# A change to a kernel

A Trainium2 kernel in raw Bass. Each change is traced through the code before it is run; then its result is given, and at the end why.

## The inputs

From the reference program:

~~~python
kernel_name = 'mk_decoder_preln_d1_seqx_r4_e7ee21'
~~~

The reference program's inputs, by name, type and shape:

~~~text
x: float32 [4, 1024, 256]
ctx_1024: float32 [4, 77, 256]
mask_BxSxS2_ik0: int32 [4, 1024, 77]
L0_attn_qkv_w: float32 [768, 256]
L0_attn_qkv_b: float32 [768]
L0_attn_out_w: float32 [256, 256]
L0_attn_out_b: float32 [256]
L0_xattn_Wq: float32 [256, 256]
L0_xattn_bq: float32 [256]
L0_xattn_Wk: float32 [256, 256]
L0_xattn_bk: float32 [256]
L0_xattn_Wv: float32 [256, 256]
L0_xattn_bv: float32 [256]
L0_xattn_Wo: float32 [256, 256]
L0_xattn_bo: float32 [256]
L0_ffn_index_b: int32 [512]
L0_ffn_index_t: int32 [512]
L0_ffn_sw1: float32 [128, 256]
L0_ffn_sb1: float32 [128]
L0_ffn_sw2: float32 [128, 256]
L0_ffn_sb2: float32 [128]
L0_ffn_sw3: float32 [256, 128]
L0_ffn_sb3: float32 [256]
L0_ffn_s_ln_g: float32 [128]
L0_ffn_s_ln_b: float32 [128]
L0_ffn_sg_w: float32 [1, 256]
L0_ffn_sg_b: float32 [1]
L0_ffn_eg_w: float32 [8, 256]
L0_ffn_eg_b: float32 [8]
L0_ffn_exp_bias: float32 [8]
L0_ffn_ew1: float32 [8, 128, 256]
L0_ffn_eb1: float32 [8, 128]
L0_ffn_ew2: float32 [8, 128, 256]
L0_ffn_eb2: float32 [8, 128]
L0_ffn_ew3: float32 [8, 256, 128]
L0_ffn_eb3: float32 [8, 256]
L0_ffn_sel_ln_g: float32 [128]
L0_ffn_sel_ln_b: float32 [128]
~~~

## The kernel

This version passes the check below. Parts that the changes do not touch are left out, as marked.

~~~python
from collections import namedtuple
from contextlib import ExitStack
import concourse.bass as bass
from concourse import mybir
F32 = mybir.dt.float32
BF16 = mybir.dt.bfloat16
I32 = mybir.dt.int32
U32 = mybir.dt.uint32
ALU = mybir.AluOpType
ACT = mybir.ActivationFunctionType
P = 128
NB, S, D = 4, 1024, 256
TPB = S // P
NT = NB * TPB
CH = D // P
NH, HD = 16, 16
HC = NH // CH
HV = HD + 1
RG = 4
KX = 77
HF = 128
NE = 8
MT = 512 // P
# ... lines 24 to 26 left out
LOW = 1e30
XSCALE = 1.0 / 16.0
GT = 4
NG = NT // GT
GW = GT * P
AHEAD = 8
# ... lines 33 to 38 stand in the diff
NMG = -(-NBLK // UB)
# ... lines 40 to 45 left out
BIAS_ROWS = 64 + NE
BW = D + 2
BASE_AT = -(-(NT + NBLK) * P * D // BW)
NOWHERE = 2 * NB * S
def wait(eng, sem, value):
    if value > 0:
        eng.wait_ge(sem, value)
def decoder_block(nc, A):
    ctx = ExitStack()
    with ctx:
        def sb(name, shape, dt=F32):
            return ctx.enter_context(nc.sbuf_tensor(name, shape, dt))
        def sem(name):
            return ctx.enter_context(nc.semaphore(name))
# ... lines 60 to 65 stand in the diff
        iota8 = sb("iota8", [P, NE])
# ... lines 67 to 69 left out
        w_qkv = sb("w_qkv", [P, CH, 3 * D])
# ... lines 71 to 89 left out
        y_bias = sb("y_bias", [P, D])
# ... lines 91 to 98 stand in the diff
        b_gate = sb("b_gate", [P, NE + 1])
# ... lines 100 to 106 left out
        xbias = sb("xbias", [P, 2, GT, KX])
# ... lines 108 to 118 left out
        rr = sb("rr", [P, NS, 3])
# ... lines 120 to 142 stand in the diff
        def kt(slot, ch):
            return arena[:, slot, ch * GW:(ch + 1) * GW]
        def qall(slot, ch):
            return arena[:, slot, (CH + ch) * GW:(CH + ch + 1) * GW]
# ... lines 147 to 149 left out
        def qpair(slot, ch):
            k = 2 * CH + 2 * ch
            return arena[:, slot, k * GW:(k + 2) * GW].rearrange("p (s n) -> p s n", s=2)
# ... lines 153 to 159 left out
                                  for n in range(4))
# ... lines 161 to 167 stand in the diff
        th = in_s[:, 512:1024]
        z_t = in_s[:, 1024:2048].rearrange("p (s n) -> p s n", s=2)
# ... lines 170 to 186 left out
        empty = sb("empty", [P, BW])
        token_u = sb("token_u", [P, NBLK], U32)
        ones16 = sb("ones16", [P, P], BF16)
        causal16 = sb("causal16", [P, P], BF16)
# ... lines 191 to 197 stand in the diff
        place = sb("place", [P, MT, NE])
# ... lines 199 to 208 stand in the diff
        m_r = sb("m_r", [P, NMG, GT])
# ... lines 210 to 232 left out
        mix = sb("mix", [P, MT, 2])
# ... lines 234 to 241 stand in the diff
        x_first = [sem(f"x_first{h}") for h in range(2)]
        x_in = [None] + [sem(f"x_in{g}") for g in range(1, NG)]
        rden_in = [sem(f"rden_in{j}") for j in range(GT)]
        mask_in = [sem(f"mask_in{g}") for g in range(2)]
        rows_stored = [sem(f"rows_stored{g}") for g in range(NG)]
        out_stored = sem("out_stored")
        (t1_done, qk_done, v_done, s_done, ktr_done, st_done, t2_done, sc_done, num_done, den_done, ptr_done,
         out_done, px_done, prep_pe, t3_done, x1_done, x12_done, ztr_done, y_done) = (
# ... lines 250 to 258 stand in the diff
            sem(f"dve_{n}") for n in ("x1", "x2", "stat", "mv", "s_masked", "qk", "qkc", "ksum", "state",
                                      "v", "max", "nmx", "attn", "den", "rden", "rsum", "xmask", "prep",
                                      "init", "first_stat", "mv_first", "u", "z", "zstat", "zmv", "out"))
        (init_pool, s_pooled, ve_ready, rr_ready, nr_ready, h2_ready, x_biased, xbias_ready,
         first_chain, zve_ready, zr_ready, x2_biased, wide_ready) = (
            sem(f"pool_{n}") for n in ("init", "s", "ve", "rr", "nr", "h2", "x_biased", "xbias",
# ... lines 265 to 269 left out
        (idx_ready, cols_ready, g_stat, g_agg, logit_ready, gate_chain, onehot_ready, pair_ready,
         rank_read, slot_ready, block_ready, mu_ready, mz_ready, mstat_done, mzmv_ready, mzn_ready, ys_ready, gsh_ready,
         ga_ready, meta_ready, token_ready) = (
            sem(f"dve_g_{n}") for n in ("idx", "cols", "stat", "agg", "logit", "gate", "onehot", "pair",
                                        "rank_read", "slot", "block", "mu", "mz", "mstat", "mzmv", "mzn", "ys", "gsh",
                                        "ga", "meta", "token"))
        h3_pooled, g_ve, g_nr, hg_ready, mve_ready, mr_ready = (
            sem(f"pool_g_{n}") for n in ("h3", "ve", "nr", "hg", "mve", "mr"))
        zeroed, placed = sem("zeroed"), sem("placed")
        hs_loaded = [sem(f"hs_loaded{k}") for k in range(NMG)]
        gathered = sem("gathered")
        emptied, based = sem("emptied"), sem("based")
        base_loaded = [sem(f"base_loaded{k}") for k in range(NMG)]
        scattered = sem("scattered")
        expert_ready = sem("expert_ready")
        we_odd_in = [sem(f"we_odd_in{k}") for k in range(2)]
        x_v = A["x"].rearrange("(g j p) d -> g p j d", p=P, j=GT)
        mask_v = A["mask"].rearrange("(g j p) k -> g p j k", p=P, j=NT // 2)
        out_v = A["out"].rearrange("(g j p) d -> g p j d", p=P, j=GT)
        rows = A["rows"].rearrange("n (a d) -> (n a) d", a=2)[0:NT * P, :]
# ... lines 290 to 293 left out
        n_base = NB * S * 2 * D // BW
        to_base = A["rows"].rearrange("n d -> (n d)")[0:n_base * BW].rearrange("(n d) -> n d", d=BW)
        base_v = to_base[BASE_AT:BASE_AT + NBLK * P, :].rearrange("(b p) d -> p b d", p=P)
# ... lines 297 to 302 stand in the diff
            return 0 <= t < NT
# ... lines 304 to 326 left out
        def rows_of(n, half):
            first = (size(n) + 1) // 2
# ... lines 329 to 331 left out
        def v_place(t):
            return bank[2][:, D:2 * D] if t else bank[0][:, 0:D]
# ... lines 334 to 338 left out
        def _(sp):
            def load(dst, src, done):
                sp.dma_start(dst, src).then_inc(done, 16)
# ... lines 342 to 350 left out
            for n in (1, 0, 2):
                part = slice(n * D, (n + 1) * D)
# ... lines 353 to 368 left out
            def spread(g):
                sp.wait_ge(rden_ready, g + 1)
                wait(sp, attn_ready, GT * g)
                for j in range(GT):
                    for ch in range(CH):
                        row = 32 * j + HC * ch
                        sp.dma_start(rden_t[:, j, ch * P:(ch + 1) * P],
                                     rden[row:row + HC, :].unsqueeze(1).to_broadcast([HC, HD, P])).then_inc(rden_in[j], 16)
            spread(0)
# ... lines 378 to 384 stand in the diff
                load(be[rows_of, 2 * HF:2 * HF + D], A["be_3"], w_moe_in)
            load(w_gate[:, :, :], chunks("w_gate"), w_moe_in)
            load(b_gate[:, :], wide("b_gate"), w_moe_in)
            load(b_pick[:, :], wide("b_pick"), w_moe_in)
            load(idx_b[:, :], A["idx_b"], w_moe_in)
            load(idx_t[:, :], A["idx_t"], w_moe_in)
            load(hs_v, empty[:, 0:D].unsqueeze(1).to_broadcast([P, NBLK, D]), zeroed)
            for t in range(NT):
                if t % GT == 1 and t // GT + 1 < NG:
                    spread(t // GT + 1)
                if t == 2 * TPB:
                    load(base_v, empty[:, :].unsqueeze(1).to_broadcast([P, NBLK, BW]), emptied)
                sp.wait_ge(x2_ready, t + 1)
                sp.dma_start(rows_v[t], x[:, t, :]).then_inc(rows_stored[t // GT], 16)
            def store_out(g):
                for lo, hi in ((0, GT),) if g < NG - 1 else ((0, 2), (2, GT)):
                    sp.wait_ge(out_ready, GT * g + hi)
                    sp.dma_start(out_v[g][:, lo:hi, :], x[:, g * GT + lo:g * GT + hi, :]).then_inc(out_stored, 16)
            def load_base(k):
                b = blocks_of(k)
                sp.wait_ge(based, 16 * MT)
# ... lines 406 to 432 left out
        def _(pe):
            def transpose(dst, src):
                return pe.transpose(dst, src, ident[:, :])
# ... lines 436 to 440 left out
            def qk_block(g, blk, dst):
                wait(pe, h1t_ready, GT * (g + 1))
                cb = BLOCKS[blk]
                for ch in range(CH):
                    mm = pe.matmul(dst[:, :], w_qkv[:, ch, cb * P:(cb + 1) * P], h1t[:, g % 3, ch, :],
                                   start=(ch == 0), stop=(ch == CH - 1))
# ... lines 447 to 455 stand in the diff
                wait(pe, qk_ready, 4 * (t // GT) + 2)
# ... lines 457 to 468 stand in the diff
                wait(pe, den_ready, g)
                wait(pe, ktok_ready, GT * g + 1)
                wait(pe, v_ready, GT * g + 2)
                for ch in range(CH):
                    for j in range(GT):
                        mm = pe.matmul(bank[2][32 * j:32 * j + 32, D:D + P], to_heads[:, ch, :],
                                       qkc(g % 2, ch)[:, tok(j)], start=(ch == 0), stop=(ch == CH - 1),
                                       skip_group_check=True)
                mm.then_inc(den_done, 1)
            def from_state(t):
                slot = (t // GT) % 2
# ... lines 480 to 504 stand in the diff
                g = i // GT + 1
                if is_tile(B):
                    wait(pe, h2_ready, B + 1)
                    wait(pe, pt_ready, B)
                    for ch in range(CH):
                        mm = transpose(bank[1][:, ch * P:(ch + 1) * P], h2[:, B % 2, ch * P:(ch + 1) * P])
                    mm.then_inc(t2_done, 1)
# ... lines 512 to 521 stand in the diff
                    qk_block(g, i % GT, bank[0])
# ... lines 523 to 543 left out
                if i == NT - 1:
                    wait(pe, x1_ready, i - 1)
                    wait(pe, qk_ready, 4 * NG)
                    centre_w3(pe)
                if is_tile(M):
                    numerators(M)
                if is_tile(K) and (K + 1) % TPB:
                    wait(pe, ktok_ready, K + 1)
                    wait(pe, x2_ready, i - 3)
                    wait(pe, h1t_ready, min(i + AHEAD + 1, NT))
# ... lines 554 to 560 stand in the diff
                                           start=True, stop=True, skip_group_check=True)
                    mm.then_inc(st_done, 1)
                if is_tile(K) and K % GT == 0:
                    denominators(K // GT)
                if i == 0:
                    pe.wait_ge(prep_act, 7)
                    pe.wait_ge(prep_dve, 5)
                if is_tile(K):
# ... lines 569 to 574 stand in the diff
                if is_tile(M):
                    wait(pe, attn_ready, M + 1)
                    wait(pe, qk_ready, min(4 * NG, 4 * g + i % GT + 1))
# ... lines 578 to 624 left out
            def centre_w3(pe):
                pe.wait_ge(prep_dve, 3)
                pe.matmul(bank[0][:, 0:D], lnb_wide[:, :], w_3[:, :], start=True, stop=False, skip_group_check=True)
                pe.matmul(bank[0][:, D:2 * D], mean128[:, :], w_3c[:, :], start=False, stop=True,
                          skip_group_check=True).then_inc(prep_pe, 1)
# ... lines 630 to 712 left out
            def y_products(pe, n, expert=None, load_expert=None):
# ... lines 714 to 723 left out
                for j in range(size(n)):
# ... lines 725 to 729 left out
                    else:
# ... lines 731 to 734 left out
                        for o in range(2):
                            at = slice(j * P + o * HB, j * P + (o + 1) * HB)
                            pe.matmul(dst[o * HB:(o + 1) * HB, :], z_t[:, n % 2, at], w[o], start=True, stop=False,
                                      skip_group_check=True)
# ... lines 739 to 755 left out
            def route_ranks(pe):
# ... lines 757 to 761 left out
                for m in range(MT - 1):
                    later = onehot16[:, m:m + 1, :].to_broadcast([P, MT - 1 - m, NE])
                    pe.matmul(bank[3][:, (m + 1) * NE:MT * NE], ones16[:, :], later, start=False, stop=False,
                              skip_group_check=True)
                for m in range(MT):
# ... lines 767 to 773 stand in the diff
            for fo in range(CH):
                context(pe, 0, fo)
            pe.wait_ge(ident_xv_in, 16 * 2)
# ... lines 777 to 789 left out
            for t in range(GT, AHEAD - 2):
                wait(pe, h1t_ready, t - 1)
                tr_h1(t, bank[2 + t % 2])
            score_bias(pe)
            for t in range(AHEAD - 2, AHEAD):
                wait(pe, h1t_ready, t - 1)
# ... lines 796 to 802 stand in the diff
# ... lines 803 to 826 left out
        def _(act):
            def copy(dst, src):
                return act.activation(dst, src, ACT.Copy)
            def flat(t):
                return t.rearrange("p c n -> p (c n)")
# ... lines 832 to 835 left out
            def evict_h1(t, src):
# ... lines 837 to 842 stand in the diff
                    wait(act, s_done, GT * (g - 1))
                    act.activation(qpar(g % 2, ch, par), qall(g % 2, ch), ACT.Identity, scale=parity[:, par:par + 1])\
                        .then_inc(qpar_ready, 1)
            def step(act, i):
                K, M, B, F = i, i - 1, i - 3, i + AHEAD
                g, blk = i // GT + 1, i % GT
                if is_tile(M):
# ... lines 850 to 856 stand in the diff
                    copy(flat(h2t[:, B % 2]), bank[1][:, 0:D]).then_inc(h2t_ready, 1)
# ... lines 858 to 866 left out
                if is_tile(K):
                    wait(act, ktr_done, K + 1)
                    wait(act, st_done, updates(K - 1))
                    copy(k_tok[:, K % 2, :], bank[2][:, 0:D]).then_inc(ktok_ready, 1)
                if i == NT - 1:
# ... lines 872 to 877 stand in the diff
                    wait(act, nmx_ready, B + 1)
                    wait(act, ptr_done, B - 1)
                    wait(act, rsum_done, B - 1)
                    act.activation(prob[:, B % 2, :], sc[:, B % 2, :], ACT.Exp, bias=nmx[:, B % 2:B % 2 + 1], scale=XSCALE,
                                   accum_out=psum_[:, B % 2:B % 2 + 1]).then_inc(exp_done, 1)
# ... lines 883 to 922 left out
            def gates(n, half):
# ... lines 924 to 932 left out
                elif is_moe(n):
                    k = UNITS[n][1]
                    own = rows_of(n, half)
# ... lines 936 to 949 left out
            act.dma_start(ident[:, :], A["ident"]).then_inc(ident_xv_in, 16)
# ... lines 951 to 956 stand in the diff
            act.dma_start(w_out[:, :, :], A["w_out"].rearrange("(c p) n -> p c n", p=P)).then_inc(consts_in, 16)
            act.dma_start(b_out[:, :], A["b_out"].partition_broadcast(P)).then_inc(consts_in, 16)
# ... lines 959 to 961 left out
            for t in range(GT):
                act.wait_ge(first_chain, 4 if t < 2 else 8)
                norm_h1(t, nr_first[:, t:t + 1], r_first[:, t:t + 1])
                if t % 2:
# ... lines 966 to 971 stand in the diff
                if t > GT:
                    evict_h1(t - 1, bank[2 + (t - 1) % 2])
                if t == AHEAD - 1:
# ... lines 975 to 981 stand in the diff
# ... lines 982 to 1000 left out
        def _(dve):
# ... lines 1002 to 1011 left out
            def v_evict(t):
                wait(dve, v_done, t + 1)
                wait(dve, num_done, t - 2)
                v_of = vp[:, t % 3].rearrange("p a (q e) -> p a q e", q=4)[:, :, 0:4:3, :]
# ... lines 1016 to 1023 left out
            def by_queries(g, ch):
# ... lines 1025 to 1027 left out
                dve.tensor_tensor(qkc(g % 2, ch), ksum(g % 2, ch), qall(g % 2, ch), ALU.mult).then_inc(qkc_ready, 1)
            def new_state(t):
                u = updates(t)
# ... lines 1031 to 1037 stand in the diff
                    if starts(t):
                        dve.tensor_scalar(now, added[:, :, par, :], own, None, ALU.mult).then_inc(state_ready, 1)
# ... lines 1040 to 1043 left out
            def mask_scores(t, lo=0, hi=RG):
                own = range(on_act(t + 1) - on_act(t), RG)
# ... lines 1046 to 1053 stand in the diff
                g = i // GT + 1
                if is_tile(M):
                    mask_scores(M, 0, 1 if i < NT else RG)
# ... lines 1057 to 1089 left out
                if g < NG:
# ... lines 1091 to 1096 stand in the diff
                    G = i // GT
                    wait(dve, xbias_ready, G - 1)
                    wait(dve, max_done, GT * (G - 1))
# ... lines 1100 to 1116 stand in the diff
                    if i % GT in (1, 2):
# ... lines 1118 to 1120 left out
                if is_tile(M):
                    wait(dve, num_done, M + 1)
                    dve.wait_ge(rden_in[M % GT], 16 * CH * (M // GT + 1))
# ... lines 1124 to 1131 stand in the diff
                    wait(dve, exp_done, B + 1)
# ... lines 1133 to 1325 left out
            def block_rows():
                rows = slice(0, BIAS_ROWS)
# ... lines 1328 to 1364 left out
            for t in range(GT):
                dve.wait_ge(t1_done, t + 1)
                dve.tensor_copy(h1t[:, 0, :, tok(t)], bank[2 + t % 2][:, 0:D].rearrange("p (c n) -> p c n", c=CH))\
                    .then_inc(h1t_ready, 1)
            dve.wait_ge(b_qkv_in, 16 * 3)
# ... lines 1370 to 1376 stand in the diff
            for ch in range(CH):
                sum_keys(0, ch)
# ... lines 1379 to 1385 stand in the diff
            dve.wait_ge(init_dve, 3)
            own = own_wide[:, :].rearrange("p (h v) -> p h v", h=HC)[:, :, HD]
            for ch in range(CH):
                dve.tensor_copy(to_heads[:, ch, HC * ch:HC * (ch + 1)], own).then_inc(init_dve, 1)
# ... lines 1390 to 1426 left out
        def _(pool):
# ... lines 1428 to 1442 left out
            def step(pool, i):
                K, M, X1, X2, L = i, i - 1, i - 2, i - 4, i + AHEAD + 1
                if is_tile(M) and (M + 1) % TPB:
# ... lines 1446 to 1449 left out
                    pool.tensor_tensor(state_wide[:, M % 2, :, :, :],
                                       state[:, M % 3, :, :, :].rearrange("p c s e -> p c (s e)").unsqueeze(2)
                                       .to_broadcast([P, CH, RG, 2 * HD]),
                                       own_pair[:, :].unsqueeze(1).unsqueeze(3).to_broadcast([P, CH, RG, 2 * HD]),
                                       ALU.mult).then_inc(wide_ready, 1)
# ... lines 1455 to 1462 stand in the diff
                    pool.tensor_scalar(ve[:, i, :], mv[:, i, :, 1], LN_EPS, 1.0, ALU.add, ALU.mult).then_inc(ve_ready, 1)
# ... lines 1464 to 1530 left out
            def at(q):
# ... lines 1532 to 1537 left out
            def normalize_gathered():
# ... lines 1539 to 1544 left out
                pool.tensor_tensor(g_nmr[:, :], g_nm[:, :], g_rstd[:, :], ALU.mult).then_inc(g_nr, 1)
# ... lines 1546 to 1552 stand in the diff
            pool.memset(zero1[:, :], 0.0)
            pool.memset(one1[:, :], 1.0)
            pool.memset(empty[:, 0:BW - 1], 0.0)
            pool.memset(empty[:, BW - 1:BW], float(NOWHERE))
# ... lines 1557 to 1563 stand in the diff
            for h in range(2):
# ... lines 1565 to 1571 stand in the diff
                    norm_h3(0)
                if NT <= i < NT + 3:
                    at(i - NT - 1)
# ... lines 1575 to 1577 left out
            for m in range(MT):
                gather(m, g_x2, rows, idx_u, gathered)
                if m == 1:
                    invert_variance(1)
            def place_bases():
                pool.wait_ge(emptied, 16)
                pool.wait_ge(meta_ready, 2)
                for m in range(MT):
                    pool.wait_ge(ga_ready, m + 1)
                    pool.indirect_dma_start(out=to_base, out_offset=bass.IndirectOffsetOnAxis(slot_y[:, m:m + 1], 0),
                                            in_=g_a[:, m, :], in_offset=None).then_inc(based, 16)
# ... lines 1589 to 1598 left out
            for q in range(3, NU + 2):
# ... lines 1600 to 1602 left out
                if q == GATHERED:
                    norm_h3(q + 2)
                    invert_variance(q - 1)
                    pool.wait_ge(slot_ready, 2)
                    pool.wait_ge(zeroed, 16)
                    for m in range(MT):
                        pool.indirect_dma_start(out=to_hs, out_offset=bass.IndirectOffsetOnAxis(slot_u[:, m:m + 1], 0),
                                                in_=hg[:, m, :], in_offset=None).then_inc(placed, 16)
# ... lines 1611 to 1627 left out
def kernel(**inputs):
# ... lines 1629 to 1634 left out
    both = lambda n, axis=1: np.concatenate([a[n + "1"], a[n + "2"]], axis=axis)
    arrays = {
# ... lines 1637 to 1666 left out
        "causal": (p[:, None] <= p[None, :]).astype(np.float32),
        "own_head": (p[:, None] // HD == np.arange(HC * HV)[None, :] // HV).astype(np.float32),
# ... lines 1669 to 1674 stand in the diff
         for k, v in arrays.items()}
    A["rows"] = nc.dram_tensor("rows", (NB * S, 2 * D), F32, kind="Internal").ap()
    A["out"] = nc.dram_tensor("out_0", (NB * S, D), F32, kind="ExternalOutput").ap()
# ... lines 1678 to 1680 left out
~~~

## The check

Each version is built for the chip and then run in the instruction-level simulator with its race detector on. The run must end, and the outputs must be finite and agree with the reference within bounds. A version can fail by a data race, a semaphore race, a deadlock, NaN or inf, wrong values, a read of memory that it has not written, or a refusal by the build. The simulator fills memory that was never written with NaN and refuses most reads of bytes that still belong to an earlier tile.

## Change 1, to the kernel above

~~~diff
--- before.py
+++ after.py
@@ -33,6 +33,7 @@
 BLOCKS = (2, 3, 0, 1)
 NS = NT + 5
 HB = P // 2
+OUT = slice(D, D + P)
 NHALF = 2 * MT + NE - 1
 NBLK = -(-NHALF // 2)
 UB = 3
@@ -60,6 +61,7 @@
         ident = sb("ident", [P, P])
         ident16 = sb("ident16", [P, P], BF16)
         causal = sb("causal", [P, P])
+        allowed = sb("allowed", [P, 3, HB])
         own_wide = sb("own_wide", [P, HC * HV])
         to_heads = sb("to_heads", [P, CH, 32])
         parity = sb("parity", [P, 2])
@@ -91,8 +93,6 @@
         we_12 = sb("we_12", [P, NE, CH, 2 * HF])
         we_3 = sb("we_3", [P, NE, D])
         be = sb("be", [BIAS_ROWS, 2 * HF + D])
-        be_rest = sb("be_rest", [BIAS_ROWS, 2 * HF + D])
-        be_mid = sb("be_mid", [BIAS_ROWS, 2 * HF + D], BF16)
         be_16 = sb("be_16", [BIAS_ROWS, 2 * HF + D], BF16)
         own_expert = sb("own_expert", [BIAS_ROWS, NE])
         w_gate = sb("w_gate", [P, CH, NE + 1])
@@ -120,23 +120,32 @@
         nr = sb("nr", [P, NS, 3])
         h1 = sb("h1", [P, 2, D])
         h1t = sb("h1t", [P, 3, CH, GW])
+        h1r = sb("h1r", [P, 2, CH, P])
+        k1r = sb("k1r", [P, 2, P])
         arena = sb("arena", [P, 3, 4 * CH * GW])
         vp = sb("vp", [P, 3, NH // 2, 2 * 2 * HD])
         k_tok = sb("k_tok", [P, 2, D])
         state = sb("state", [P, 3, CH, 2, HD])
         state_wide = sb("state_wide", [P, 2, CH, RG, 2 * HD])
         own_pair = sb("own_pair", [P, RG])
+        be_rest = state_wide[:, :, :, :, :].rearrange("p s c r e -> p (s c r e)")[0:BIAS_ROWS, :]
         den = sb("den", [P, P])
         rden = sb("rden", [P, P])
         rden_t = sb("rden_t", [P, GT, D])
-        s_t = sb("s_t", [P, RG, 4, P])
+        scored = sb("scored", [P, RG * 4 * P])
+        s_t = scored[:, 0:RG * 3 * P].rearrange("p (r g s n) -> p r g s n", r=RG, g=3, s=2)
         attn_t = sb("attn_t", [P, 2, CH, P])
         h2 = sb("h2", [P, 2, D])
+        be_mid = h2[0:BIAS_ROWS, 0, :].bitcast(BF16)
         h2t = sb("h2t", [P, 2, CH, P])
         sc = sb("sc", [P, 2, KX])
         mx = sb("mx", [P, 2])
         nmx = sb("nmx", [P, 2])
         prob = sb("prob", [P, 2, KX])
+        late = state[:, :, :, :, :].rearrange("p r c s e -> p (r c s e)")
+        over = late[:, 0:NE * 2 * MT].rearrange("p (e k) -> p e k", e=NE)
+        past = late[:, NE * 2 * MT:NE * 2 * (MT + NBLK)].rearrange("p (b e) -> p b e", e=NE)
+        block_oh = prob[:, :, :].rearrange("p s k -> p (s k)")[0:BIAS_ROWS, 0:2 * NBLK * NE].rearrange("p (b e) -> p b e", e=NE)
         psum_ = sb("psum_", [P, 2])
         rsum = sb("rsum", [P, 2])
         prob_t = sb("prob_t", [KX, 2, P])
@@ -161,7 +170,7 @@
         ctx_t, xk_t, xv_t = (prep_[:, 4 * CH * D + n * CH * NB * KX:4 * CH * D + (n + 1) * CH * NB * KX]
                              .rearrange("p (c n) -> p c n", c=CH) for n in range(3))
         in_h = h1t[:, :, :, :].rearrange("p s c n -> p (s c n)")
-        in_s = s_t[:, :, :, :].rearrange("p r a n -> p (r a n)")
+        in_s = scored[:, :]
         h3 = in_h[:, 0:1024].rearrange("p (j d) -> p j d", j=GT)
         h3t = in_h[:, 1024:3072].rearrange("p (s c n) -> p s c n", s=2, c=CH)
         hx = in_s[:, 0:512]
@@ -191,7 +200,6 @@
         one1 = sb("one1", [P, 1])
         iota16 = sb("iota16", [P, 2 * NBLK])
         iota64 = sb("iota64", [P, 2 * MT])
-        over = sb("over", [P, NE, 2 * MT])
         blocks = sb("blocks", [P, NE])
         end_block = sb("end_block", [P, NE])
         base = sb("base", [P, NE])
@@ -199,10 +207,8 @@
         slot_f = sb("slot_f", [P, MT])
         slot_u = sb("slot_u", [P, MT], U32)
         slot_y = sb("slot_y", [P, MT], U32)
-        past = sb("past", [P, 2 * NBLK, NE])
         block_e = sb("block_e", [P, 2 * NBLK])
         block_i = sb("block_i", [P, 2 * NBLK], I32)
-        block_oh = sb("block_oh", [BIAS_ROWS, 2 * NBLK, NE])
         block_sum = sb("block_sum", [BIAS_ROWS, 2 * NBLK])
         block_hot = sb("block_hot", [BIAS_ROWS, 2 * NBLK], BF16)
         m_ve = sb("m_ve", [P, GT])
@@ -234,8 +240,9 @@
         g_zstats = sb("g_zstats", [P, MT, 6])
         g_zmv = sb("g_zmv", [P, MT, 2])
         sbank = [ctx.enter_context(nc.psum_tensor(f"sbank{i}", [P, 512], F32)) for i in range(RG)]
-        bank = [ctx.enter_context(nc.psum_tensor(f"bank{i}", [P, 512], F32)) for i in range(4)]
-        ident_xv_in, consts_in, ones_set = sem("ident_xv_in"), sem("consts_in"), sem("ones_set")
+        banks = ctx.enter_context(nc.psum_tensor("bank", [P, 4, 512], F32))
+        bank = [banks[:, i, :] for i in range(4)]
+        ident_xv_in, consts_in = sem("ident_xv_in"), sem("consts_in")
         b_qkv_in, w_xk_in, w_xq_in, w_xo_in, w_ffn_in, w_moe_in = (
             sem(f"{n}_in") for n in ("b_qkv", "w_xk", "w_xq", "w_xo", "w_ffn", "w_moe"))
         w_qk_in = sem("w_qk_in")
@@ -250,9 +257,9 @@
             sem(f"pe_{n}") for n in ("t1", "qk", "v", "s", "ktr", "st", "t2", "xscore", "num", "den", "ptr",
                                      "out", "px", "prep", "t3", "x1", "x12", "ztr", "y"))
         (s_copied, h1_ready, h1t_ready, ktok_ready, qpar_ready, h2t_ready, exp_done, pt_ready, prep_act,
-          h3_ready, h3t_ready, hx_ready, th_ready) = (
+          h3_ready, h3t_ready, hx_ready, th_ready, turn_ready) = (
             sem(f"act_{n}") for n in ("s", "h1", "h1t", "ktok", "qpar", "h2t", "exp", "pt", "prep",
-                                      "h3", "h3t", "hx", "th"))
+                                      "h3", "h3t", "hx", "th", "turn"))
         (x1_ready, x2_ready, stat_done, mv_ready, s_masked, qk_ready, qkc_ready, ksum_ready, state_ready,
          v_ready, max_done, nmx_ready, attn_ready, den_ready, rden_ready, rsum_done, xmask_ready, prep_dve,
          init_dve, first_stat, mv_first_ready, u_ready, z_ready, zstat_done, zmv_ready, out_ready) = (
@@ -297,6 +304,21 @@
         block = ctx.enter_context(nc.Block())
         def tok(t):
             return slice((t % GT) * P, (t % GT + 1) * P)
+        def part(t, c):
+            first = (t % GT) * P + c * HB
+            return slice(first, first + HB)
+        def side(c):
+            return slice(c * HB, (c + 1) * HB)
+        def turns_h1(t):
+            return t + 1 if t < 2 else 2 * t
+        def turns_k1(t):
+            return min(2 * t + 3, 2 * NT)
+        def turned(ap):
+            return ap.rearrange("p c (k n) -> p c k n", k=2)[:, :, ::-1, :]
+        def region(r):
+            return sbank[r][:, 0:3 * P].rearrange("p (g s n) -> p g s n", g=3, s=2)
+        def numerators_at(ch):
+            return bank[3 - 2 * ch]
         def starts(t):
             return t % TPB == 0
         def is_tile(t):
@@ -378,7 +400,7 @@
             sp.wait_ge(x1_ready, 1)
             load(we_12[:, :, :, :], A["we_12"].rearrange("e (c p) n -> p e c n", p=P), w_moe_in)
             load(we_3[:, :, :], A["we_3"].rearrange("e p n -> p e n"), w_moe_in)
-            sp.wait_ge(init_pool, 1)
+            sp.wait_ge(init_pool, 2)
             for part in range(3):
                 rows_of = slice(32 * part, 32 * part + NE)
                 load(be[rows_of, 0:2 * HF], A["be_12"], w_moe_in)
@@ -447,9 +469,13 @@
                 mm.then_inc(qk_done, 1)
             def values(t):
                 wait(pe, h1t_ready, t + 1)
-                for ch in range(CH):
-                    mm = pe.matmul(v_place(t), h1t[:, (t // GT) % 3, ch, tok(t)], w_qkv[:, ch, 2 * D:3 * D],
-                                   start=(ch == 0), stop=(ch == CH - 1))
+                wait(pe, turn_ready, turns_h1(t))
+                for of in range(CH):
+                    for ch in range(CH):
+                        mm = pe.matmul(v_place(t)[:, of * P:(of + 1) * P],
+                                       h1r[:, t % 2, ch, :] if of else h1t[:, (t // GT) % 3, ch, tok(t)],
+                                       w_qkv[:, ch, 2 * D + of * P:2 * D + (of + 1) * P],
+                                       start=(ch == 0), stop=(ch == CH - 1), skip_group_check=True)
                 mm.then_inc(v_done, 1)
             def scores(t):
                 slot = (t // GT) % 2
@@ -457,12 +483,19 @@
                 wait(pe, qpar_ready, 4 * (t // GT + 1))
                 wait(pe, s_masked, 2 * t)
                 wait(pe, s_copied, 2 * t)
-                for ch in range(CH):
-                    for r in range(RG):
-                        rows = slice(32 * r, 32 * r + 32)
-                        both = sbank[r][:, 2 * ch * P:2 * (ch + 1) * P].rearrange("p (s n) -> p s n", s=2)
-                        mm = pe.matmul(both, kt(slot, ch)[rows, tok(t)], qpair(slot, ch)[rows, :, tok(t)],
-                                       start=True, stop=True)
+                for c in range(2):
+                    for ch in range(CH):
+                        for r in range(RG):
+                            rows = slice(32 * r, 32 * r + 32)
+                            at = side(ch if c == 0 else 1 - ch)
+                            keys = kt(slot, ch)[rows, part(t, c)]
+                            if c == 0:
+                                queries = qpair(slot, ch)[rows, :, tok(t)].rearrange("p s (k n) -> p k s n", k=2)
+                                mm = pe.matmul(region(r)[at, 0:2 + ch:1 + ch, :, :], keys, queries,
+                                               start=True, stop=True, skip_group_check=True)
+                            else:
+                                mm = pe.matmul(region(r)[at, 1 + ch, :, :], keys, qpair(slot, ch)[rows, :, part(t, 1)],
+                                               start=True, stop=True, skip_group_check=True)
                 mm.then_inc(s_done, 1)
             def denominators(g):
                 wait(pe, qkc_ready, 2 * g + 2)
@@ -480,25 +513,34 @@
                 wait(pe, h1t_ready, min(t + 1 + AHEAD + 1, NT))
                 wait(pe, x2_ready, t - 2)
                 wait(pe, wide_ready, updates(t))
+                wait(pe, max_done, t - 1)
                 for ch in range(CH):
-                    pe.matmul(bank[3][:, ch * P:(ch + 1) * P],
+                    pe.matmul(numerators_at(ch)[:, OUT],
                               state_wide[:, (t - 1) % 2, ch, :, :].rearrange("p r e -> p (r e)"),
-                              qall(slot, ch)[:, tok(t)], start=(ch == 0), stop=False, skip_group_check=True)
+                              qall(slot, ch)[:, tok(t)], start=True, stop=False, skip_group_check=True)
             def numerators(t):
                 wait(pe, h1t_ready, min(t + 1 + AHEAD + 1, NT))
                 wait(pe, x2_ready, t - 2)
                 first = starts(t)
+                wait(pe, max_done, t - 1)
                 wait(pe, s_masked, on_dve(t + 1))
                 wait(pe, s_pooled, on_act(t + 1))
                 wait(pe, v_ready, t + 1)
-                for ch in range(CH):
+                for c in range(2):
                     for par in range(2):
-                        for r in range(RG):
-                            head = HC * ch + 2 * r + par
-                            v_of = vp[:, t % 3, head // 2, 32 * par:32 * par + 32]
-                            mm = pe.matmul(bank[3][32 * r:32 * r + 32, ch * P:(ch + 1) * P], v_of,
-                                           s_t[:, r, 2 * ch + par, :], start=(first and ch + par == 0),
-                                           stop=(ch + par == 2), skip_group_check=True)
+                        for low in range(2):
+                            ch = low if c == 0 else 1 - low
+                            for r in range(RG):
+                                head = HC * ch + 2 * r + par
+                                v_of = vp[side(low), t % 3, head // 2, 32 * par:32 * par + 32]
+                                if c == 0:
+                                    pe.matmul(numerators_at(ch)[32 * r:32 * r + 32, OUT], v_of,
+                                              s_t[side(low), r, 0:2 + ch:1 + ch, par, :], start=(first and par == 0),
+                                              stop=False, skip_group_check=True)
+                                else:
+                                    mm = pe.matmul(numerators_at(ch)[32 * r:32 * r + 32, D + HB:D + P], v_of,
+                                                   s_t[side(low), r, 1 + ch, par, :], start=False,
+                                                   stop=(par == 1), skip_group_check=True)
                 mm.then_inc(num_done, 1)
             def step(pe, i):
                 K, M, B, F, V = i, i - 1, i - 3, i + AHEAD, i + 1
@@ -512,10 +554,11 @@
                 if is_tile(K):
                     wait(pe, qk_ready, 4 * (K // GT) + 2)
                     wait(pe, ktok_ready, K)
+                    wait(pe, turn_ready, turns_k1(K))
                     wait(pe, den_ready, -(-K // GT))
                     wait(pe, v_ready, K + 1)
                     for ch in range(CH):
-                        mm = transpose(bank[2][:, ch * P:(ch + 1) * P], kt((K // GT) % 2, ch)[:, tok(K)])
+                        mm = transpose(bank[2][:, ch * P:(ch + 1) * P], k1r[:, K % 2, :] if ch else kt((K // GT) % 2, 0)[:, tok(K)])
                     mm.then_inc(ktr_done, 1)
                 if g < NG:
                     wait(pe, x1_ready, i - 1)
@@ -554,7 +597,7 @@
                     wait(pe, v_ready, K + 1)
                     for ch in range(CH):
                         for r in range(RG):
-                            col = D + ch * 2 * HD
+                            col = ch * 2 * HD
                             v_of = vp[:, K % 3, RG * ch + r, :].rearrange("p (q e) -> p q e", q=4)[:, 0:4:3, :]
                             mm = pe.matmul(bank[3][32 * r:32 * r + 32, col:col + 2 * HD],
                                            k_tok[:, K % 2, ch * P + 32 * r:ch * P + 32 * r + 32], v_of,
@@ -569,6 +612,8 @@
                     scores(K)
                 if is_tile(B):
                     wait(pe, exp_done, B + 1)
+                    if is_tile(M):
+                        wait(pe, attn_ready, M + 1)
                     transpose(bank[1][0:KX, 0:P], prob[:, B % 2, :]).then_inc(ptr_done, 1)
                 if i >= NT:
                     to_features(pe, i - NT)
@@ -767,7 +812,7 @@
                     mm = pe.matmul(bank[3][:, MT * NE:(MT + 1) * NE], ones16[:, :], onehot16[:, m, :], start=False,
                                    stop=(m == MT - 1), skip_group_check=True)
                 mm.then_inc(rank_pe, 1)
-            pe.wait_ge(ones_set, 1)
+            pe.wait_ge(init_pool, 1)
             for n in range(14):
                 pe.matmul(sbank[3][:, :], ones16[:, :], ones16[:, 0:1].to_broadcast([P, 512]), start=True, stop=True)
             pe.wait_ge(w_xk_in, 16 * 3)
@@ -796,7 +841,7 @@
                 tr_h1(t, bank[2 + t % 2])
                 value_tables(pe, t % 2)
             pe.wait_ge(init_dve, 5)
-            pe.wait_ge(consts_in, 16 * 6)
+            pe.wait_ge(consts_in, 16 * 7)
             pe.wait_ge(h1t_ready, AHEAD)
             for i in range(NT + 4):
                 step(pe, i)
@@ -837,6 +882,16 @@
                 wait(act, t1_done, t + 1)
                 copy(h1t[:, (t // GT) % 3, :, tok(t)], src[:, 0:D].rearrange("p (c n) -> p c n", c=CH))\
                     .then_inc(h1t_ready, 1)
+            def turn_h1(t):
+                wait(act, h1t_ready, t + 1)
+                wait(act, v_done, t - 1)
+                copy(h1r[:, t % 2, :, :].rearrange("p c (k n) -> p c k n", k=2), turned(h1t[:, (t // GT) % 3, :, tok(t)]))\
+                    .then_inc(turn_ready, 1)
+            def turn_k1(t):
+                wait(act, qk_ready, 4 * (t // GT) + 2)
+                wait(act, ktr_done, t - 1)
+                copy(k1r[:, t % 2, :].rearrange("p (c k n) -> p c k n", c=1, k=2),
+                     turned(kt((t // GT) % 2, 1)[:, tok(t)].unsqueeze(1))).then_inc(turn_ready, 1)
             def parities(g, ch):
                 for par in range(2):
                     wait(act, qk_ready, 4 * g + 3 + ch)
@@ -850,7 +905,7 @@
                     for r in range(on_act(M + 1) - on_act(M)):
                         wait(act, s_done, M + 1)
                         wait(act, num_done, M)
-                        copy(flat(s_t[:, r, :, :]), sbank[r][:, :]).then_inc(s_copied, 1)
+                        copy(s_t[:, r, :, :, :].rearrange("p g s n -> p (g s n)"), sbank[r][:, 0:3 * P]).then_inc(s_copied, 1)
                 if is_tile(B):
                     wait(act, t2_done, B + 1)
                     wait(act, sc_done, B - 1)
@@ -872,6 +927,10 @@
                     norm_h3(0)
                 if is_tile(F):
                     evict_h1(F, bank[3])
+                if is_tile(i + 2):
+                    turn_h1(i + 2)
+                if is_tile(i + 1):
+                    turn_k1(i + 1)
                 if g < NG and blk >= 2:
                     parities(g, blk - 2)
                 if is_tile(B):
@@ -951,6 +1010,7 @@
             act.dma_start(ctx_t, A["ctx_t"].rearrange("(c p) n -> p c n", p=P)).then_inc(w_xk_in, 16)
             act.dma_start(b_xqkv[:, :, :], A["b_xqkv"]).then_inc(w_xk_in, 16)
             act.dma_start(causal[:, :], A["causal"]).then_inc(consts_in, 16)
+            act.dma_start(allowed[:, :, :], A["allowed"]).then_inc(consts_in, 16)
             act.dma_start(parity[:, :], A["parity"]).then_inc(consts_in, 16)
             act.dma_start(own_wide[:, :], A["own_head"]).then_inc(consts_in, 16)
             act.dma_start(iota8[:, :], A["iota8"]).then_inc(consts_in, 16)
@@ -966,6 +1026,8 @@
                     evict_context(1, t // 2)
             for eo in range(CH):
                 evict_table(eo)
+            for t in range(2):
+                turn_h1(t)
             for t in range(GT, AHEAD):
                 act.wait_ge(first_chain, 12)
                 norm_h1(t, nr_first[:, t:t + 1], r_first[:, t:t + 1])
@@ -975,7 +1037,8 @@
                     act.wait_ge(prep_pe, 7)
                     copy(c_score[:, :], sbank[2][:, 0:NB * KX]).then_inc(prep_act, 1)
             evict_h1(AHEAD - 1, bank[2 + (AHEAD - 1) % 2])
-            act.wait_ge(consts_in, 16 * 6)
+            act.wait_ge(consts_in, 16 * 7)
+            turn_k1(0)
             for ch in range(CH):
                 parities(0, ch)
             for i in range(NT + 4):
@@ -1031,7 +1094,7 @@
                 wait(dve, st_done, u + 1)
                 wait(dve, wide_ready, updates(t - 2))
                 wait(dve, state_ready, 2 * u)
-                added = bank[3][:, D:D + CH * 2 * HD].rearrange("p (c s e) -> p c s e", c=CH, s=2)
+                added = bank[3][:, 0:CH * 2 * HD].rearrange("p (c s e) -> p c s e", c=CH, s=2)
                 for par in range(2):
                     own = parity[:, par:par + 1]
                     now = state[:, t % 3, :, par, :]
@@ -1046,8 +1109,8 @@
                 for r in own[lo:hi]:
                     wait(dve, s_done, t + 1)
                     wait(dve, num_done, t)
-                    dve.tensor_tensor(s_t[:, r, :, :], sbank[r][:, :].rearrange("p (s q) -> p s q", s=4),
-                                      causal[:, :].unsqueeze(1).to_broadcast([P, 4, P]), ALU.mult)\
+                    dve.tensor_tensor(s_t[:, r, :, :, :], region(r),
+                                      allowed[:, :, :].unsqueeze(2).to_broadcast([P, 3, 2, HB]), ALU.mult)\
                         .then_inc(s_masked, 1)
             def step(dve, i):
                 K, M, X1, B, X2, V, L = i, i - 1, i - 2, i - 3, i - 4, i + 1, i + AHEAD + 1
@@ -1091,6 +1154,17 @@
                     qk_evict(4 * g + i % GT, bank[0])
                 if is_tile(M) and i < NT:
                     mask_scores(M, 1)
+                if is_tile(B):
+                    dve.wait_ge(init_pool, 2)
+                    dve.wait_ge(sc_done, B + 1)
+                    wait(dve, exp_done, B - 1)
+                    dve.wait_ge(xbias_ready, B // GT + 1)
+                    dve.tensor_tensor_reduce(sc[:, B % 2, :], bank[1][:, 0:KX], xbias[:, (B // GT) % 2, B % GT, :], 1.0, -LOW,
+                                             ALU.add, ALU.max, mx[:, B % 2:B % 2 + 1]).then_inc(max_done, 1)
+                if is_tile(B):
+                    wait(dve, max_done, B + 1)
+                    dve.tensor_scalar(nmx[:, B % 2:B % 2 + 1], mx[:, B % 2:B % 2 + 1], -XSCALE, None, ALU.mult)\
+                        .then_inc(nmx_ready, 1)
                 if is_tile(V):
                     v_evict(V)
                 if i % GT == 0 and i // GT < NG:
@@ -1100,17 +1174,6 @@
                     dve.wait_ge(mask_in[GT * G // (NT // 2)], 16)
                     dve.tensor_scalar(xbias[:, G % 2, :, :], xmask[:, GT * G:GT * (G + 1), :], 0, -FAR,
                                       ALU.is_equal, ALU.mult).then_inc(xmask_ready, 1)
-                if is_tile(B):
-                    dve.wait_ge(init_pool, 1)
-                    dve.wait_ge(sc_done, B + 1)
-                    wait(dve, exp_done, B - 1)
-                    dve.wait_ge(xbias_ready, B // GT + 1)
-                    dve.tensor_tensor_reduce(sc[:, B % 2, :], bank[1][:, 0:KX], xbias[:, (B // GT) % 2, B % GT, :], 1.0, -LOW,
-                                             ALU.add, ALU.max, mx[:, B % 2:B % 2 + 1]).then_inc(max_done, 1)
-                if is_tile(B):
-                    wait(dve, max_done, B + 1)
-                    dve.tensor_scalar(nmx[:, B % 2:B % 2 + 1], mx[:, B % 2:B % 2 + 1], -XSCALE, None, ALU.mult)\
-                        .then_inc(nmx_ready, 1)
                 if i == NT - 1:
                     centre_w3()
                 if g < NG:
@@ -1124,8 +1187,9 @@
                     if is_tile(K):
                         wait(dve, st_done, updates(K + 1))
                     wait(dve, out_done, M - 1)
-                    dve.tensor_tensor(attn_t[:, M % 2, :, :].rearrange("p c n -> p (c n)"), bank[3][:, 0:D],
-                                      rden_t[:, M % GT, :], ALU.mult).then_inc(attn_ready, 1)
+                    dve.tensor_tensor(attn_t[:, M % 2, :, :], banks[:, 3:0:-2, OUT],
+                                      rden_t[:, M % GT, :].rearrange("p (c n) -> p c n", c=CH), ALU.mult)\
+                        .then_inc(attn_ready, 1)
                 if is_tile(K) and (K + 1) % TPB:
                     new_state(K)
                 if is_tile(B):
@@ -1370,7 +1434,7 @@
             dve.tensor_scalar(b_qk[:, :], b_qk[:, :], EPS, None, ALU.add).then_inc(init_dve, 1)
             first_stats_of(GT, AHEAD)
             dve.wait_ge(init_dve, 1)
-            dve.wait_ge(init_pool, 1)
+            dve.wait_ge(init_pool, 2)
             for n in range(4):
                 qk_evict(n, sbank[n])
             v_evict(0)
@@ -1379,7 +1443,7 @@
             for ch in range(CH):
                 by_queries(0, ch)
             first_stats_of(AHEAD, AHEAD + 1)
-            dve.wait_ge(consts_in, 16 * 6)
+            dve.wait_ge(consts_in, 16 * 7)
             dve.wait_ge(ident_xv_in, 16 * 2)
             dve.tensor_copy(ident16[:, :], ident[:, :]).then_inc(init_dve, 1)
             dve.memset(to_heads[:, :, :], 0.0).then_inc(init_dve, 1)
@@ -1455,8 +1519,8 @@
                 if is_tile(M):
                     for r in range(on_act(M + 1) - on_act(M)):
                         wait(pool, s_copied, 2 * M + r + 1)
-                        pool.tensor_tensor(s_t[:, r, :, :], s_t[:, r, :, :],
-                                           causal[:, :].unsqueeze(1).to_broadcast([P, 4, P]), ALU.mult)\
+                        pool.tensor_tensor(s_t[:, r, :, :, :], s_t[:, r, :, :, :],
+                                           allowed[:, :, :].unsqueeze(2).to_broadcast([P, 3, 2, HB]), ALU.mult)\
                             .then_inc(s_pooled, 1)
                 if is_tile(X1) or is_tile(L) or is_tile(X2):
                     wait(pool, mv_ready, i + 1)
@@ -1546,7 +1610,7 @@
                 for m in range(2, MT):
                     pool.tensor_scalar(hg[:, m, :], g_x2[:, m, :], g_nm[:, m:m + 1], g_rstd[:, m:m + 1], ALU.add, ALU.mult)\
                         .then_inc(hg_ready, 1)
-            pool.memset(ones16[:, :], 1.0).then_inc(ones_set, 1)
+            pool.memset(ones16[:, :], 1.0).then_inc(init_pool, 1)
             pool.memset(neg_half[:, :], -0.5)
             pool.memset(neg_many[:, :], -0.5)
             pool.memset(mean128[:, :], 1.0 / HF)
@@ -1557,7 +1621,7 @@
             pool.memset(vp[:, :, :, :], 0.0)
             pool.memset(mv[:, :, :, :], 1.0)
             pool.memset(be[:, :], 0.0).then_inc(init_pool, 1)
-            pool.wait_ge(init_pool, 1)
+            pool.wait_ge(init_pool, 2)
             chain_first(0, 2)
             chain_first(2, GT)
             chain_first(GT, AHEAD)
@@ -1565,7 +1629,7 @@
                 n = NT // 2
                 pool.dma_start(xmask[:, h * n:(h + 1) * n, :], mask_v[h]).then_inc(mask_in[h], 16)
             chain_first(AHEAD, AHEAD + 1)
-            pool.wait_ge(consts_in, 16 * 6)
+            pool.wait_ge(consts_in, 16 * 7)
             for i in range(NT + 4):
                 step(pool, i)
                 if i == NT - 2:
@@ -1669,6 +1733,10 @@
         "parity": np.stack([(p // HD) % 2 == 0, (p // HD) % 2 == 1], axis=1).astype(np.float32),
         "iota8": np.tile(np.arange(NE, dtype=np.float32), (P, 1)),
     }
+    q = np.arange(HB)
+    low, up = p[:, None] < HB, p[:, None] >= HB
+    own = p[:, None] % HB <= q[None, :]
+    arrays["allowed"] = np.stack([own, low | own, up | own], axis=1).astype(np.float32)
     arrays = {k: np.ascontiguousarray(v) for k, v in arrays.items()}
     nc = bacc.Bacc("TRN2", target_bir_lowering=False, num_devices=1)
     A = {k: nc.dram_tensor(f"in_{k}", v.shape, mybir.dt.from_np(v.dtype), kind="ExternalInput").ap()
~~~

### Trace

1. The diff, hunk by hunk.
- `OUT` is columns 256..384. New buffers are `allowed`, `h1r`, `k1r` and `scored`.
- `be_rest`, `be_mid`, `over`, `past` and `block_oh` become views of `state_wide`, `h2`, `state`, `state` and `prob`.
- The four `bank` tensors become one tensor `banks`. `ones_set` folds into `init_pool`, and `turn_ready` is added.
- Helpers `part`, `side`, `turns_*`, `turned`, `region` and `numerators_at` are added.
- PE: `values`, `scores`, `from_state`, `numerators`, the K transpose, the state columns and the ptr wait change.
- ACT: two turning copies are added and the score copy shrinks.
- DVE: mask, max/nmx order, attention read and state read change. Pool: mask and init counts change.
- `consts_in` goes from 6 to 7 DMAs, and the host builds `allowed`.

2. Alias sizes. `state` has 3·2·2·16 = 192 floats. NHALF = 15 and NBLK = 8, so `over` is 0..64 and `past` is 64..8·2·12 = 192, an exact fit. `prob` has 154 floats and `block_oh` needs 128. `state_wide` has 2·2·4·32 = 512, equal to 2·HF+D. `h2[0:72, 0, :]` is 256 floats, 512 as BF16. `scored` stays 2048 wide, so `in_s` is unchanged, and `s_t` takes 1536 of it.

3. Alias lifetimes. Are the old contents dead when the routing code writes? The writers of all five views lie in left-out lines. `over`, `past` and `block_oh` belong to routing. By the end of its steps DVE has waited on `num_done`, `sc_done` and `exp_done` for the last tiles. The place of the `be` split cannot be seen, so this stays a residual risk.

4. Semaphore counts. Pool increments `init_pool` at `ones16` (1) and at `be` (2), both on one FIFO engine. PE waits for 1, and the printed later waits ask for 2. `consts_in` gets causal, allowed, parity, own_wide, iota8, w_out and b_out, which is 7; the printed waits all say `16 * 7`.

5. `turn_ready` on ACT. The order is h1(0)=1, h1(1)=2, k1(0)=3, then at each step i h1(i+2) and k1(i+1): h1(2)=4, k1(1)=5, h1(3)=6. `turns_h1(2)` = 4 and `turns_h1(3)` = 6 agree; `turns_k1(1)` = 5. At the end h1(31) = 62, k1(30) = 63 and k1(31) = 64 = `min(65, 64)`. Correct throughout.

6. Can turning deadlock? `values(i+1)` needs h1(i+1), made in ACT step i-1. `turn_h1(i+2)` waits `v_done` i+1, meaning values(i), from PE step i-1. `turn_k1(i+1)` waits `ktr_done` i, tile i-1. For i = 3 it waits `qk_ready` 6, evicted in DVE step 1. No cycle in the loop. In the prologue `turn_h1(0)` follows `evict_table`; PE's place for values(0) is left out, so that order is not decided here.

7. Reuse of `h1r` and `k1r`. Slot t%2 is rewritten after `v_done >= t-1`, values(t-2) finished, and after `ktr_done >= t-1`. The K slot in `arena` is overwritten from DVE step 4g, whose `mask_scores` follows `s_done` 4g, itself after PE waited for the turn. The `h1t` slot rewritten at step i belongs to tile i+8, while the turn reads tile i+2. Ordered.

8. Scores. For c=0, ch0 writes the lower half, groups 0 and 1; ch1 writes the upper half, groups 0 and 2. For c=1, ch0 writes upper group 1 and ch1 lower group 2. All six half-groups are written, so the 384-column copy meets no NaN. The outputs are disjoint, every one starts, and none accumulates. Each sbank r is written by row tile r only, so row tiles never share it.

9. Mask. Group 0 is low keys by low queries: `own`. Group 1 lower is low keys by high queries, all allowed; upper is high by high: `low | own`. Group 2 is mirrored: `up | own`. Host and layout agree.

10. V and K halves. `values` uses `h1r` for the second 128 columns, so ch1 heads hold swapped tokens. Upper scores of ch1 in groups 0 and 2 are low keys, and upper `vp` of ch1 is low tokens. Lower group 2 is high keys, and lower `vp` of ch1 is high tokens. The state product sums over tokens, and both `k_tok` ch1 (through `k1r`) and `vp` ch1 are swapped alike. Values agree.

11. Accumulation bits. The Trainium skill's PSUM page says a start clears the whole bank in the quadrants written. In `from_state` each ch now has its own bank, 3 or 1, so `start=True` for both is needed and right. At a first tile, par 0 starts each r in its own quadrant of its bank, and par 1 and c=1 accumulate. Could another bank 1 start fall between `from_state` and `numerators`? Both wait `max_done >= t-1`, which is tile i-3 of the same step, so the cross-attention score must have been issued first. The ptr transpose comes later. The call in 523-543 is unseen.

12. Does that wait hang? DVE now does max(B) before `v_evict` and before attention. It needs `sc_done` B+1, `exp_done` B-1 and xbias group B//4. For i=3 that is xbias 1, made from DVE step 0. xmask(G) waits `max_done` 4(G-1), and by step 4G tile 4G-3 is already done. No circle.

13. Bank 1 conflicts. DVE's score read ends before `numerators` by `max_done`. Its attention read ends before ptr by the added `attn_ready, M + 1`. ACT's ptr copy follows ptr. The next t2 waits `pt_ready`. For i > NT there is no M and no attention read.

14. Bank 3. State sums now sit in 0:64, where h1 transposes also land. The state product waits for `h1t_ready` i+9, so ACT has read tile i+8. PE step i+1 waits `x1_ready` i, which DVE gives after `new_state(i)`; the exact place of the next transpose is unseen, but the bank was shared before.

15. Row tiles in `numerators`. Within c=0, rows 0 go to bank 3 and rows 64 to bank 1; in c=1 they swap. At the change, the last rows-64 products and the first rows-0 products both hit bank 1. The skill's PSUM page warns that different row tiles must not write one bank × quadrant at once. Products for the same quadrant are four instructions apart and can overlap on the chip. They are same-engine writes in issue order with completion in order, so whether the race detector models this is open. This is the sharpest doubt.

16. Operands. `banks[:, 3:0:-2, OUT]` selects banks 3 then 1, shape [P,2,128], matching `rden_t` and `attn_t`. It is one PSUM input. Moving [64,2,64] against output [32,128] has equal counts, and `route_ranks` already mixes such ranks. Start partitions are multiples of 32 or 64.

17. Weighing. No certain fault appears. The riskiest new accesses are the bank 1 numerators, closed by `wait(pe, max_done, t - 1)` and `wait(pe, attn_ready, M + 1)`; the row-tile swap and the unseen alias writers remain. The forecast is a pass, with a data race as the likeliest alternative.

Verdict before the run: it passes the check (chance of passing: 69 in 100).

### Result

The version failed with a data race.

~~~text
PsumBankConflict: PSUM bank conflict (core 0): PE WRITE(bank) and the earlier PE WRITE(bank) both use PSUM bank 5, partitions 0-31, and nothing orders them: the earlier instruction is PE instruction #129 and engine PE is only synchronized with PE instructions through #112. PSUM collision: two Tensor Engine matmuls from different row tiles (stationary operands at SBUF partitions 64 and 0, tiling mode 64x32) write the same PSUM bank quadrant (partitions 0-31 and 0-31) without ordering. The PE array runs different row tiles of one tiling mode concurrently; on trn2 this is NRT error 1004 (PSUM_COLLISION) at 4 or more fp32 columns per matmul and silently wrong sums at 1-2 columns.
Prior Instruction I-607 :  PE Matmult out=[dt.float32@bank_set+768:[[2048, 32], [1, 128]]] in=[dt.float32@scored_set+131136:[[2048, 64], [256, 2], [1, 64]], dt.float32@vp_set+98592:[[1536, 64], [1, 32]]] start_tensor_calc=False stop_tensor_calc=False tile_size=(64, 32) tile_position=(64, 0) 
Current Instruction I-611 :  PE Matmult out=[dt.float32@bank_set+832:[[2048, 32], [1, 64]]] in=[dt.float32@scored_set+256:[[2048, 64], [1, 64]], dt.float32@vp_set+256:[[1536, 64], [1, 32]]] start_tensor_calc=False stop_tensor_calc=False tile_size=(64, 32) tile_position=(0, 0) 
~~~

## Trying a fix

Step 15 found it: bank 5 is `bank[1]`; I-607 is a `c=0`, `low=1` product at row 64, I-611 the `c=1`, `low=0` product at row 0. PE must wait for the `c=0` products. No semaphore is left to allocate, so `init_pool`, idle at 2, counts them.

~~~diff
--- before.py
+++ after.py
@@ -535,11 +535,14 @@
                                 v_of = vp[side(low), t % 3, head // 2, 32 * par:32 * par + 32]
                                 if c == 0:
-                                    pe.matmul(numerators_at(ch)[32 * r:32 * r + 32, OUT], v_of,
-                                              s_t[side(low), r, 0:2 + ch:1 + ch, par, :], start=(first and par == 0),
-                                              stop=False, skip_group_check=True)
+                                    mm = pe.matmul(numerators_at(ch)[32 * r:32 * r + 32, OUT], v_of,
+                                                   s_t[side(low), r, 0:2 + ch:1 + ch, par, :],
+                                                   start=(first and par == 0), stop=False, skip_group_check=True)
                                 else:
                                     mm = pe.matmul(numerators_at(ch)[32 * r:32 * r + 32, D + HB:D + P], v_of,
                                                    s_t[side(low), r, 1 + ch, par, :], start=False,
                                                    stop=(par == 1), skip_group_check=True)
+                    if c == 0:
+                        mm.then_inc(init_pool, 1)
+                        wait(pe, init_pool, 2 + t + 1)
                 mm.then_inc(num_done, 1)
             def step(pe, i):
@@ -843,4 +846,5 @@
             pe.wait_ge(init_dve, 5)
             pe.wait_ge(consts_in, 16 * 7)
+            pe.wait_ge(init_pool, 2)
             pe.wait_ge(h1t_ready, AHEAD)
             for i in range(NT + 4):
~~~

The increment sits on the last `c=0` product, and matmuls complete in order, so both row tiles finish before the banks change hands. `attn_ready` separates successive tiles. PE first waits for Pool's two increments, so its own come after all that the other waits on `init_pool` count; the total for tile t is `2 + t + 1`. A left-out use of `init_pool` would upset that count, and the alias views or unseen bank 1 accesses may hide another fault. Chance of passing: 74 in 100.

The patched version passed the check.

The run confirms that ordering the two `c` passes removes the collision; the patched version was not run on a chip. This is a cure: one wait covers `bank[1]` and `bank[3]`, so no other printed place needs mending. It gives up the overlap of the two passes. That `init_pool` is "idle at 2" was read from the printed lines alone, and no printed line or message shows that no semaphore was left to allocate. The extra `pe.wait_ge(init_pool, 2)` was not tested alone.

## Why change 1 failed

The rule that decides is in the Trainium skill's PSUM page and in the message: matmuls from different row tiles of one tiling mode may not write one bank and quadrant at the same time, and software has to order them. Queue order on TensorE is not enough. Before the change `v_of` spanned all 128 partitions, so the numerators had a single row tile.

The hazard is real on the chip: the page measures error 1004 at four or more fp32 columns, and these products have 128 and 64.

The trace in hindsight. Step 15 found the exact place: "the last rows-64 products and the first rows-0 products both hit bank 1". It even said that they "can overlap on the chip". It then left the matter at "same-engine writes in issue order with completion in order, so whether the race detector models this is open". Completion in order does not cure the hazard: the PSUM page records the collision by measurement though both writers are TensorE. With no semaphore between the `c` passes, the fault was certain in the code.

Step 17 then says "No certain fault appears" and closes the bank 1 numerators by `max_done` and `attn_ready`. Neither wait stands between the two `c` passes of one tile, so they do not order row tile 64 against row tile 0 there.

Step 15 also left the bank 3 half without a count: rows 0 in `c == 0`, rows 64 in `c == 1`, with the nearest same-quadrant products twelve apart and equally unordered. The wait in the patched version stands before both. Steps 2, 5 and 8 hold on a recount.

To carry over. When a change spreads matmuls over different row tiles of one tiling mode, list for each PSUM bank and quadrant the row tiles that write it, and require a completion wait or an explicit drain wherever the row tile changes. Issue order on TensorE does not replace that wait or drain.
